# A change to a kernel

A Trainium2 kernel in Tile for eight cores. Each change is traced through the code before it is run; then its result is given, and at the end why.

## The inputs

From the reference program:

~~~python
kernel_name = 'mk_flamingo_gated_d1_seqx_r8_4a3276'
~~~

The reference program's inputs, by name, type and shape, before any split over the cores:

~~~text
x: bfloat16 [8, 128, 256]
ctx_2048: bfloat16 [8, 128, 256]
g_xattn: bfloat16 [1]
g_ffn: bfloat16 [1]
L0_xattn_wq: bfloat16 [256, 256]
L0_xattn_bq: bfloat16 [256]
L0_xattn_wkv: bfloat16 [512, 256]
L0_xattn_bkv: bfloat16 [512]
L0_xattn_wp: bfloat16 [256, 256]
L0_xattn_bp: bfloat16 [256]
L0_ffn_gate_weight: bfloat16 [64, 256]
L0_ffn_Wg: bfloat16 [64, 176, 256]
L0_ffn_Wu: bfloat16 [64, 176, 256]
L0_ffn_Wd: bfloat16 [64, 256, 176]
L0_ffn_Sg: bfloat16 [352, 256]
L0_ffn_Su: bfloat16 [352, 256]
L0_ffn_Sd: bfloat16 [256, 352]
~~~

## The kernel

This version passes the check below.

~~~python
import concourse.bass as bass
from concourse import mybir
ACT = mybir.ActivationFunctionType
ALU = mybir.AluOpType
AX = mybir.AxisListType
F32 = mybir.dt.float32
BF = mybir.dt.bfloat16
MAGIC = 12582912.0
NQ, QW = 4, 64
GROUPS = [list(range(8))]
ALL = ("core_a", "core_b", "hbm")
def input_shard_spec():
    return {
        "x": (ALL, None, None),
        "ctx_2048": (ALL, None, None),
        "L0_ffn_Wg": (ALL, None, None),
        "L0_ffn_Wu": (ALL, None, None),
        "L0_ffn_Wd": (ALL, None, None),
    }
def kernel(tc, ins, outs):
    from contextlib import ExitStack
    with ExitStack() as es:
        _body(es, tc, ins, outs)
def _body(es, tc, ins, outs):
    nc = tc.nc
    V, S, G, T = nc.vector, nc.scalar, nc.gpsimd, nc.tensor
    cp = es.enter_context(tc.tile_pool(name="cp", bufs=1))
    wk = es.enter_context(tc.tile_pool(name="wk", bufs=3))
    pA = es.enter_context(tc.tile_pool(name="pA", bufs=4, space=bass.MemoryType.PSUM))
    pB = es.enter_context(tc.tile_pool(name="pB", bufs=2, space=bass.MemoryType.PSUM))
    pC = es.enter_context(tc.tile_pool(name="pC", bufs=2, space=bass.MemoryType.PSUM))
    ET = mybir.EngineType
    es.enter_context(tc.manual_schedule(engines={ET.PE, ET.Activation, ET.DVE, ET.Pool}))
    def bank(pool, dt=F32):
        return pool.tile([128, 512 if dt == F32 else 1024], dt, tag="bank", name="bank")
    def sb(shape, dt, name):
        return cp.tile(shape, dt, name=name)
    def flat(ap):
        return ap.rearrange("p a b -> p (a b)")
    xall = sb([128, 8, 256], BF, "xall")
    gall = sb([128, 8, 8], BF, "gall")
    yr = [sb([128, 8, QW], BF, f"yr{q}") for q in range(NQ)]
    fall = [sb([128, 8, QW], BF, f"fall{q}") for q in range(NQ)]
    shared = [xall[:], gall[:]] + [t[:] for t in yr + fall]
    def exchange(out, in_, acquire=None, **kw):
        sem = next(slots)
        inc = cc.remote_dma_broadcast_einops(out, in_, remote_sem=sem, **kw)
        cc.wait_inc(sem, inc, acquire=[out if acquire is None else acquire])
    ALLGATHER = dict(repeat="R p f -> S p R f")
    ALLTOALL = dict(rearrange="R p S f -> S p R f")
    x_sb = sb([128, 256], BF, "x_sb")
    nc.sync.dma_start(x_sb[:], ins["x"][0])
    ctx_sb = sb([128, 256], BF, "ctx_sb")
    wq_sb = sb([128, 2, 256], BF, "wq_sb")
    nc.scalar.dma_start(wq_sb[:], ins["L0_xattn_wq"].rearrange("(t p) h -> p t h", p=128))
    nc.sync.dma_start(ctx_sb[:], ins["ctx_2048"][0])
    wkv_sb = sb([128, 4, 256], BF, "wkv_sb")
    wkv_r = ins["L0_xattn_wkv"].rearrange("(t p) h -> p t h", p=128)
    nc.scalar.dma_start(wkv_sb[:, 0:2], wkv_r[:, 0:2])
    nc.sync.dma_start(wkv_sb[:, 2:4], wkv_r[:, 2:4])
    S.preload_act_table_set("natural_log_exp_and_others")
    bkv_b = sb([128, 512], BF, "bkv_b")
    nc.sync.dma_start(bkv_b[:], ins["L0_xattn_bkv"][:].unsqueeze(0).broadcast_to([128, 512]))
    wp_sb = sb([128, 2, 256], BF, "wp_sb")
    nc.sync.dma_start(wp_sb[:], ins["L0_xattn_wp"].rearrange("(t p) h -> p t h", p=128))
    bp_b = sb([128, 256], BF, "bp_b")
    nc.sync.dma_start(bp_b[:], ins["L0_xattn_bp"][:].unsqueeze(0).broadcast_to([128, 256]))
    gate_sb = sb([64, 256], BF, "gate_sb")
    nc.sync.dma_start(gate_sb[:], ins["L0_ffn_gate_weight"][:, :])
    gg = sb([128, 2], BF, "gg")
    nc.sync.dma_start(gg[:, 0:1], ins["g_xattn"][:].unsqueeze(0).broadcast_to([128, 1]))
    nc.sync.dma_start(gg[:, 1:2], ins["g_ffn"][:].unsqueeze(0).broadcast_to([128, 1]))
    bpT = sb([128, 2], BF, "bpT")
    nc.sync.dma_start(bpT[:], ins["L0_xattn_bp"].rearrange("(t p) -> p t", p=128))
    sg_sb = sb([88, 4, 256], BF, "sg_sb")
    su_sb = sb([88, 4, 256], BF, "su_sb")
    sd_sb = sb([128, 2, 352], BF, "sd_sb")
    nc.sync.dma_start(sg_sb[:], ins["L0_ffn_Sg"].rearrange("(t p) h -> p t h", p=88))
    nc.sync.dma_start(su_sb[:], ins["L0_ffn_Su"].rearrange("(t p) h -> p t h", p=88))
    nc.sync.dma_start(sd_sb[:], ins["L0_ffn_Sd"].rearrange("(t p) m -> p t m", p=128))
    wT = {n: sb([128, 2, 1408], BF, "wT" + n) for n in "gu"}
    wdT = [sb([128, 1, 2048], BF, f"wdT{b}") for b in range(2)]
    for n in "gu":
        nc.sync.dma_start_transpose(out=wT[n][:], in_=ins["L0_ffn_W" + n].rearrange("e m h -> (e m) h"))
    wd_r = ins["L0_ffn_Wd"].rearrange("e h m -> (e h) m")
    for b in range(2):
        nc.sync.dma_start_transpose(out=wdT[b][:], in_=wd_r[:, 48 * b : 48 * b + 128])
    ident = sb([128, 128], BF, "ident")
    tri0 = sb([128, 128], BF, "tri0")
    tri = sb([128, 128], BF, "tri")
    G.memset(ident[:], 1.0)
    G.affine_select(out=ident[:], in_=ident[:], compare_op=ALU.is_equal, fill=0.0, base=0,
                    pattern=[[-1, 128]], channel_multiplier=1)
    bq_sb = sb([128, 2], BF, "bq_sb")
    nc.gpsimd.dma_start(bq_sb[:], ins["L0_xattn_bq"].rearrange("(t p) -> p t", p=128))
    iota = sb([128, 96], BF, "iota")
    identf = sb([128, 128], F32, "identf")
    hbuf = [sb([128, 2, 128], BF, f"hbuf{i}") for i in range(3)]
    def pool_constants():
        G.tensor_copy(identf[:], ident[:])
        G.iota(iota[:], pattern=[[1, 96]], base=1, channel_multiplier=0, allow_small_or_imprecise_dtypes=True)
        G.memset(tri0[:], 1.0)
        G.affine_select(out=tri0[:], in_=tri0[:], compare_op=ALU.is_gt, fill=0.0, base=0,
                        pattern=[[1, 128]], channel_multiplier=-1)
        G.tensor_scalar(tri[:], ident[:], -1024.0, None, ALU.mult)
        G.tensor_tensor(tri[:], tri[:], tri0[:], ALU.add)
        for t in hbuf:
            G.memset(t[:], 0.0)
    ones = sb([128, 128], BF, "ones")
    V.memset(ones[:], 1.0)
    avg = sb([128, 128], BF, "avg")
    V.memset(avg[:], 1.0 / 128.0)
    hm = sb([128, 2], F32, "hm")
    V.memset(hm[:, 0:1], 0.0)
    V.memset(hm[:, 1:2], 1.0)
    for g in range(4):
        V.memset(hm[32 * g : 32 * g + 16, 0:1], 1.0)
        V.memset(hm[32 * g : 32 * g + 16, 1:2], 0.0)
    msk = sb([128, 9, 8], BF, "msk")
    V.memset(msk[:, 8], 0.0)
    off = sb([128, 9, 8], BF, "off")
    V.memset(off[:], 1024.0)
    V.memset(off[0:1], 1152.0)
    V.memset(off[:, 8], 0.0)
    eps = sb([128, 1], F32, "eps")
    V.memset(eps[:], 1e-5)
    mg = sb([128, 2], F32, "mg")
    V.memset(mg[:, 0:1], MAGIC)
    V.memset(mg[:, 1:2], -MAGIC)
    vaug = sb([128, 16, 17], BF, "vaug")
    V.memset(vaug[:], 1.0)
    def layer_norm_stats(src, tag):
        st = sb([128, 6], F32, "st" + tag)
        V.bn_stats(st[:], src)
        mv = sb([128, 2], F32, "mv" + tag)
        V.bn_aggr(mv[:], st[:])
        rstd = sb([128, 1], F32, "rstd" + tag)
        S.activation(rstd[:], mv[:, 1:2], ACT.Ln, bias=eps[:])
        S.activation(rstd[:], rstd[:], ACT.Exp, scale=-0.5)
        return mv, rstd
    def w_amax(w, name):
        a = sb([128, 2], F32, name + "_amax")
        V.tensor_reduce(a[:], w[:], AX.X, ALU.max, apply_absolute_value=True)
        return a
    def w_scales(a, name):
        s = sb([128, 2], F32, name + "_s")
        V.tensor_scalar(s[:], a[:], 1.0 / 127.0, 1e-8, ALU.mult, ALU.max)
        inv = sb([128, 2], F32, name + "_inv")
        V.reciprocal(inv[:], s[:])
        return s, inv
    def evac(dst, src, eng):
        if eng is S:
            S.activation(dst, src, ACT.Copy)
        else:
            V.tensor_copy(dst, src)
    def warm(n, w=512, ps=None):
        ps = bank(pA) if ps is None else ps
        for _ in range(n):
            T.matmul(ps[:, 0:w], lhsT=ones[:], rhs=ones[:].unsqueeze(1).broadcast_to([128, w // 128, 128]), start=True, stop=True)
    def transposes(ps, blocks):
        for o, src in blocks:
            p, w = src.shape
            T.transpose(ps[0:w, o : o + p], src, ident[0:p, 0:p])
    warm(6)
    mv, rstd = layer_norm_stats(x_sb[:], "a")
    psct = bank(pC, BF)
    for k in range(2):
        T.transpose(psct[:, k * 128 : (k + 1) * 128], ctx_sb[:, k * 128 : (k + 1) * 128], ident[:])
    pswk = bank(pB, BF)
    transposes(pswk, [((k * 2 + c) * 128, wkv_sb[:, c, k * 128 : (k + 1) * 128]) for k in range(2) for c in range(2)])
    pswv = bank(pB, BF)
    transposes(pswv, [((k * 2 + c) * 128, wkv_sb[:, 2 + c, k * 128 : (k + 1) * 128]) for k in range(2) for c in range(2)])
    warm(2, 256)
    s_wq, inv_wq = w_scales(w_amax(wq_sb, "wq"), "wq")
    xc = sb([128, 256], F32, "xc")
    V.tensor_scalar(xc[:], x_sb[:], mv[:, 0:1], rstd[:], ALU.subtract, ALU.mult)
    wq_t = sb([128, 2, 256], F32, "wq_t")
    wqi = sb([128, 2, 256], BF, "wqi")
    ctxT = sb([128, 2, 128], BF, "ctxT")
    wkT = sb([128, 2, 256], BF, "wkT")
    S.activation(wq_t[:, 0], wq_sb[:, 0], ACT.Identity, scale=inv_wq[:, 0:1], bias=mg[:, 0:1])
    G.tensor_scalar(wq_t[:, 1], wq_sb[:, 1], inv_wq[:, 1:2], MAGIC, ALU.mult, ALU.add)
    S.activation(flat(ctxT[:]), psct[:, 0:256], ACT.Copy)
    S.activation(wqi[:, 0], wq_t[:, 0], ACT.Identity, bias=mg[:, 1:2])
    G.tensor_scalar(wqi[:, 1], wq_t[:, 1], MAGIC, 1.0, ALU.subtract, ALU.mult)
    S.activation(flat(wkT[:]), pswk[:, 0:512], ACT.Copy)
    pool_constants()
    amax = sb([128, 1], F32, "amax1")
    V.tensor_reduce(amax[:], xc[:], AX.X, ALU.max, apply_absolute_value=True)
    s_wq4 = sb([128, 2], F32, "s_wq4")
    V.tensor_scalar(s_wq4[:], s_wq[:], 0.25, None, ALU.mult)
    s1 = sb([128, 1], F32, "s1")
    V.tensor_scalar(s1[:], amax[:], 1.0 / 127.0, 1e-8, ALU.mult, ALU.max)
    inv1 = sb([128, 1], F32, "inv1")
    V.reciprocal(inv1[:], s1[:])
    xt = sb([128, 256], F32, "xt")
    V.tensor_scalar(xt[:], xc[:], inv1[:], MAGIC, ALU.mult, ALU.add)
    bq4 = sb([128, 2], F32, "bq4")
    V.tensor_scalar(bq4[:], bq_sb[:], 0.25, None, ALU.mult)
    xdq = sb([128, 256], BF, "xdq")
    V.tensor_scalar(xdq[:], xt[:], MAGIC, s1[:], ALU.subtract, ALU.mult)
    pswq = bank(pC, BF)
    for c in range(2):
        transposes(pswq, [((k * 2 + c) * 128, wqi[:, c, k * 128 : (k + 1) * 128]) for k in range(2)])
    psk = [bank(pA), bank(pA)]
    def keys(i):
        for c in range(2):
            for k in range(2):
                T.matmul(psk[i][:, c * 128 : (c + 1) * 128], lhsT=wkT[:, k, c * 128 : (c + 1) * 128], rhs=ctxT[:, k, :],
                         start=(k == 0), stop=False)
            T.matmul(psk[i][:, c * 128 : (c + 1) * 128], lhsT=bkv_b[:, c * 128 : (c + 1) * 128], rhs=avg[:],
                     start=False, stop=True)
    wqT = sb([128, 2, 256], BF, "wqT")
    S.activation(flat(wqT[:]), pswq[:, 0:512], ACT.Copy)
    keys(0)
    psxd = bank(pB, BF)
    for k in range(2):
        T.transpose(psxd[:, k * 128 : (k + 1) * 128], xdq[:, k * 128 : (k + 1) * 128], ident[:])
    keys(1)
    k2 = sb([128, 2, 2, 128], BF, "k2")
    psk_v = [t[:, 0:256].rearrange("p (c f) -> p c f", c=2) for t in psk]
    xdqT = sb([128, 2, 128], BF, "xdqT")
    V.tensor_copy(flat(xdqT[:]), psxd[:, 0:256])
    S.activation(k2[:, :, 1], psk_v[1], ACT.Copy, scale=hm[:, 1:2])
    V.tensor_scalar(k2[:, :, 0], psk_v[0], hm[:, 0:1], None, ALU.mult)
    psq = [bank(pA), bank(pA)]
    for c in range(2):
        for k in range(2):
            T.matmul(psq[c][:, 0:128], lhsT=wqT[:, k, c * 128 : (c + 1) * 128], rhs=xdqT[:, k, :], start=(k == 0), stop=(k == 1))
    qT = [sb([128, 128], BF, f"qT{c}") for c in range(2)]
    V.tensor_scalar(qT[0][:], psq[0][:, 0:128], s_wq4[:, 0:1], bq4[:, 0:1], ALU.mult, ALU.add)
    S.activation(qT[1][:], psq[1][:, 0:128], ACT.Identity, scale=s_wq4[:, 1:2], bias=bq4[:, 1:2])
    wvT = sb([128, 2, 256], BF, "wvT")
    S.activation(flat(wvT[:]), pswv[:, 0:512], ACT.Copy)
    warm(4, 256)
    wp_amax = w_amax(wp_sb, "wp")
    pss = [None] * 4
    pst = [None] * 4
    negmax = sb([128, 4, 4], BF, "negmax")
    pT = sb([128, 4, 4, 128], BF, "pT")
    tg = sb([128, 2], F32, "tg")
    for g in range(4):
        pss[g] = bank(pA)
        for c in range(2):
            sl = slice(32 * g, 32 * g + 32)
            T.matmul(pss[g][:, c * 256 : (c + 1) * 256], lhsT=qT[c][sl, :], rhs=k2[sl, c].rearrange("p r f -> p (r f)"),
                     start=True, stop=True)
    psv = bank(pB)
    def scores_t(g, pool):
        pst[g] = bank(pool)
        sl = slice(32 * g, 32 * g + 32)
        for i in range(4):
            c, r = i // 2, i % 2
            T.matmul(pst[g][:, i * 128 : (i + 1) * 128], lhsT=k2[sl, c, r, :], rhs=qT[c][sl, :], start=(i == 0), stop=False)
    scores_t(0, pC)
    scores_t(1, pC)
    scores_t(2, pB)
    def rowmax(g, eng=V):
        eng.tensor_reduce(negmax[:, g], pss[g][:, :].rearrange("p (a b) -> p a b", b=128), AX.X, ALU.max, negate=True)
    def exps(g):
        for i in range(4):
            T.matmul(pst[g][:, i * 128 : (i + 1) * 128], lhsT=negmax[:, g, i : i + 1].broadcast_to([128, 128]), rhs=ident[:],
                     start=False, stop=(i == 3))
        S.activation(pT[:, g].rearrange("p a b -> p (a b)"), pst[g][:, :], ACT.Exp)
    def pv(pso, g):
        for i in range(4):
            h = 8 * (i // 2) + 2 * g + i % 2
            T.matmul(pso[:, h * 17 : (h + 1) * 17], lhsT=pT[:, g, i, :], rhs=vaug[:, h, :], start=True, stop=True)
    s_wp = sb([128, 2], F32, "s_wp")
    inv_wp = sb([128, 2], F32, "inv_wp")
    wp_t = sb([128, 2, 256], F32, "wp_t")
    wpi = sb([128, 2, 256], F32, "wpi")
    gsum = sb([64, 1], F32, "gsum")
    gc = sb([64, 256], F32, "gc")
    S.activation(gc[:], gate_sb[:], ACT.Copy, scale=1.0 / 256.0, accum_out=gsum[:])
    S.activation(gc[:], gate_sb[:], ACT.Identity, scale=-1.0, bias=gsum[:])
    G.tensor_scalar(s_wp[:], wp_amax[:], 1.0 / 127.0, 1e-8, ALU.mult, ALU.max)
    for k in range(2):
        T.matmul(psv[:, 0:256], lhsT=ctxT[:, k, :], rhs=wvT[:, k, :], start=(k == 0), stop=False)
    T.matmul(psv[:, 0:256], lhsT=ident[:], rhs=bkv_b[:, 256:512], start=False, stop=True)
    S.activation(vaug[:, :, 0:16], psv[:, 0:256].rearrange("p (h d) -> p h d", d=16), ACT.Copy)
    rowmax(0)
    exps(0)
    rowmax(1)
    V.reciprocal(inv_wp[:], s_wp[:])
    for c in range(2):
        G.tensor_scalar(wp_t[:, c], wp_sb[:, c], inv_wp[:, c : c + 1], MAGIC, ALU.mult, ALU.add)
    cc = es.enter_context(tc.collective(replica_groups=GROUPS, shared_outs=shared, sems=2 + 2 * NQ))
    slots = iter(cc.sems)
    exps(1)
    scores_t(3, pA)
    rowmax(2)
    exps(2)
    psg = bank(pB)
    for k in range(2):
        T.transpose(psg[:, k * 64 : (k + 1) * 64], gc[:, k * 128 : (k + 1) * 128], identf[0:64, 0:64])
    rowmax(3)
    exps(3)
    psoA = bank(pA)
    pv(psoA, 0)
    pv(psoA, 1)
    pv(psoA, 2)
    for c in range(2):
        V.tensor_scalar(wpi[:, c], wp_t[:, c], MAGIC, s_wp[:, c : c + 1], ALU.subtract, ALU.mult)
    S.activation(tg[:], gg[:], ACT.Exp, scale=2.0)
    gateT = sb([128, 2, 64], F32, "gateT")
    S.activation(flat(gateT[:]), psg[:, 0:128], ACT.Copy, scale=-1.0)
    gate2 = sb([128, 2, 2, 64], BF, "gate2")
    S.activation(gate2[:, :, 0], gateT[:], ACT.Copy)
    pswp = bank(pC)
    def wp_transpose(c):
        for k in range(2):
            T.transpose(pswp[:, (k * 2 + c) * 128 : (k * 2 + c + 1) * 128], wpi[:, c, k * 128 : (k + 1) * 128], identf[:])
    wp_transpose(0)
    psoB = bank(pA)
    pv(psoB, 3)
    wp_transpose(1)
    wpT = sb([128, 2, 256], BF, "wpT")
    S.activation(flat(wpT[:]), pswp[:, :], ACT.Copy)
    psw2 = bank(pC)
    for k in range(2):
        for t in range(2):
            T.matmul(psw2[:, k * 64 : (k + 1) * 64], lhsT=wpi[:, t, k * 128 : (k + 1) * 128], rhs=gateT[:, t],
                     start=(t == 0), stop=(t == 1))
    w2 = sb([128, 2, 2, 64], BF, "w2")
    psw2_v = psw2[:, 0:128].rearrange("p (k e) -> p k e", k=2)
    S.activation(w2[:, :, 0], psw2_v, ACT.Copy)
    psxt = bank(pB, BF)
    for k in range(2):
        T.transpose(psxt[:, k * 128 : (k + 1) * 128], x_sb[:, k * 128 : (k + 1) * 128], ident[:])
    xT = sb([128, 2, 128], BF, "xT")
    S.activation(flat(xT[:]), psxt[:, 0:256], ACT.Copy)
    wbank = bank(pA)
    psxg = bank(pB)
    warm(1, 512, wbank)
    rs = sb([128, 2, 8], F32, "rs")
    o_sb = sb([128, 2, 8, 16], F32, "o_sb")
    so = sb([128, 2], F32, "so")
    def recip(pso, q0, q1):
        o_v = pso[:, 0:272].rearrange("p (c q d) -> p c q d", c=2, d=17)
        V.reciprocal(rs[:, :, q0:q1].unsqueeze(3), o_v[:, :, q0:q1, 16:17])
    def normalise(pso, q0, q1):
        o_v = pso[:, 0:272].rearrange("p (c q d) -> p c q d", c=2, d=17)
        V.tensor_tensor(o_sb[:, :, q0:q1], o_v[:, :, q0:q1, 0:16],
                        rs[:, :, q0:q1].unsqueeze(3).broadcast_to([128, 2, q1 - q0, 16]), ALU.mult)
    def absmax(q0, q1, i):
        V.tensor_reduce(so[:, i : i + 1], o_sb[:, :, q0:q1], AX.XYZ, ALU.max, apply_absolute_value=True)
    recip(psoA, 0, 6)
    V.tensor_tensor(gate2[:, :, 1], gateT[:], gate2[:, :, 0], ALU.subtract)
    normalise(psoA, 0, 6)
    V.tensor_scalar(tg[:], tg[:], 1.0, None, ALU.add)
    recip(psoB, 6, 8)
    absmax(0, 6, 0)
    normalise(psoB, 6, 8)
    V.tensor_scalar(so[:, 0:1], so[:, 0:1], 1e-8 * 127.0, None, ALU.max)
    absmax(6, 8, 1)
    V.reciprocal(tg[:], tg[:])
    V.tensor_scalar(so[:, 0:1], so[:, 0:1], so[:, 1:2], 1.0 / 127.0, ALU.max, ALU.mult)
    V.tensor_scalar(tg[:], tg[:], -2.0, 1.0, ALU.mult, ALU.add)
    invo = sb([128, 1], F32, "invo")
    V.reciprocal(invo[:], so[:, 0:1])
    sotg = sb([128, 1], F32, "sotg")
    V.tensor_tensor(sotg[:], so[:, 0:1], tg[:, 0:1], ALU.mult)
    ot = sb([128, 256], F32, "ot")
    V.tensor_scalar(ot[:], o_sb[:].rearrange("p c q d -> p (c q d)"), invo[:], MAGIC, ALU.mult, ALU.add)
    for n, src in enumerate((xT[:, 0], xT[:, 1], bpT[:, 0:1].broadcast_to([128, 128]), bpT[:, 1:2].broadcast_to([128, 128]))):
        for i in range(2):
            T.matmul(psxg[:, n // 2 * 64 : n // 2 * 64 + 64], lhsT=src, rhs=gate2[:, n % 2, i],
                     start=(n % 2 == 0 and i == 0), stop=(n % 2 == 1 and i == 1))
    swT = {n: sb([128, 2, 352], BF, "swT" + n) for n in "gu"}
    sdT = sb([88, 4, 256], BF, "sdT")
    def prep_s(n, w):
        ps = bank(pB, BF)
        transposes(ps, [(k * 352 + t * 88, w[:, t, k * 128 : (k + 1) * 128]) for k in range(2) for t in range(4)])
        evac(flat(swT[n][:]), ps[:, 0:704], S)
    prep_s("g", sg_sb)
    warm(2, 512, wbank)
    psot = bank(pC)
    for k in range(2):
        T.transpose(psot[:, k * 128 : (k + 1) * 128], ot[:, k * 128 : (k + 1) * 128], identf[:])
    odqT = sb([128, 2, 128], BF, "odqT")
    V.tensor_tensor(w2[:, :, 1], psw2_v, w2[:, :, 0], ALU.subtract)
    xb = sb([128, 256], F32, "xb")
    V.scalar_tensor_tensor(out=xb[:], in0=bp_b[:], scalar=tg[:, 0:1], in1=x_sb[:], op0=ALU.mult, op1=ALU.add)
    V.tensor_scalar(flat(odqT[:]), psot[:, 0:256], MAGIC, None, ALU.subtract)
    xga = sb([128, 64], F32, "xga")
    V.tensor_copy(xga[:], psxg[:, 0:64])
    xg = sb([128, 64], F32, "xg")
    V.scalar_tensor_tensor(out=xg[:], in0=psxg[:, 64:128], scalar=tg[:, 0:1], in1=xga[:], op0=ALU.mult, op1=ALU.add)
    prep_s("u", su_sb)
    psx = bank(pA)
    for k in range(2):
        T.matmul(psx[:, 0:256], lhsT=odqT[:, k, :], rhs=wpT[:, k, :], start=(k == 0), stop=(k == 1))
    psl = bank(pA)
    for k in range(2):
        for i in range(2):
            T.matmul(psl[:, 0:64], lhsT=odqT[:, k, :], rhs=w2[:, k, i], start=(k == 0 and i == 0), stop=(k == 1 and i == 1))
    warm(6, 512, wbank)
    x1 = sb([128, 256], F32, "x1")
    V.scalar_tensor_tensor(out=x1[:], in0=psx[:, 0:256], scalar=sotg[:], in1=xb[:], op0=ALU.mult, op1=ALU.add)
    lgs = sb([128, 64], F32, "lgs")
    V.scalar_tensor_tensor(out=lgs[:], in0=psl[:, 0:64], scalar=sotg[:], in1=xg[:], op0=ALU.mult, op1=ALU.add)
    st2 = sb([128, 6], F32, "st2")
    V.bn_stats(st2[:], x1[:])
    lg = lgs[:].rearrange("p (a b) -> p a b", b=8)
    gm = sb([128, 8], F32, "gm")
    V.tensor_reduce(gm[:], lg, AX.X, ALU.max)
    mv2 = sb([128, 2], F32, "mv2")
    V.bn_aggr(mv2[:], st2[:])
    rstd2 = sb([128, 1], F32, "rstd2")
    S.activation(rstd2[:], mv2[:, 1:2], ACT.Ln, bias=eps[:])
    S.activation(rstd2[:], rstd2[:], ACT.Exp, scale=-0.5)
    g8 = sb([128, 8], F32, "g8")
    V.max(g8[:], gm[:])
    pen = sb([128, 8], F32, "pen")
    V.tensor_scalar(pen[:], gm[:], g8[:, 2:3], -1e30, ALU.is_lt, ALU.mult)
    tmp = sb([128, 8, 8], F32, "tmp")
    V.tensor_tensor(tmp[:], lg, pen[:].unsqueeze(2).broadcast_to([128, 8, 8]), ALU.add)
    nmx = sb([128, 1], F32, "nmx")
    V.tensor_scalar(nmx[:], g8[:, 0:1], rstd2[:], -1.0, ALU.mult, ALU.mult)
    E = sb([128, 64], F32, "E")
    esum = sb([128, 1], F32, "esum")
    S.activation(E[:], lgs[:], ACT.Exp, scale=rstd2[:], bias=nmx[:], accum_out=esum[:])
    S.preload_act_table_set("silu_and_others")
    t8 = sb([128, 8], F32, "t8")
    V.max(t8[:], flat(tmp[:]))
    xnb = sb([128, 256], BF, "xnb")
    V.tensor_scalar(xnb[:], x1[:], mv2[:, 0:1], rstd2[:], ALU.subtract, ALU.mult)
    V.tensor_scalar(E[:], E[:], 1e-30, None, ALU.max)
    gw = sb([128, 8, 8], BF, "gw")
    V.scalar_tensor_tensor(out=flat(gw[:]), in0=flat(tmp[:]), scalar=t8[:, 5:6], in1=E[:], op0=ALU.is_ge, op1=ALU.mult)
    exchange(gall[:], gw[:], **ALLTOALL)
    exchange(xall[:], xnb[:], **ALLGATHER)
    G.affine_select(out=wdT[0][:, 0, :], in_=wdT[0][:, 0, :], compare_op=ALU.is_gt, fill=0.0, base=48,
                    pattern=[[0, 2048]], channel_multiplier=-1)
    psxn = bank(pC, BF)
    for k in range(2):
        T.transpose(psxn[:, k * 128 : (k + 1) * 128], xnb[:, k * 128 : (k + 1) * 128], ident[:])
    xnTb = sb([128, 2, 128], BF, "xnTb")
    V.tensor_copy(flat(xnTb[:]), psxn[:, 0:256])
    tgr = sb([128, 1], F32, "tgr")
    V.reciprocal(tgr[:], esum[:])
    V.tensor_tensor(tgr[:], tgr[:], tg[:, 1:2], ALU.mult)
    warm(1, 512, wbank)
    psg = bank(pB)
    psu = bank(pB)
    def shared_up(ps, n, t):
        for k in range(2):
            T.matmul(ps[0:88, t * 128 : (t + 1) * 128], lhsT=swT[n][:, k, t * 88 : (t + 1) * 88], rhs=xnTb[:, k, :],
                     start=(k == 0), stop=(k == 1))
    for t in range(4):
        shared_up(psg, "g", t)
    for t in range(2):
        shared_up(psu, "u", t)
    hs_g = sb([88, 512], BF, "hs_g")
    S.activation(hs_g[:], psg[0:88, :], ACT.Silu)
    hs = sb([88, 4, 128], BF, "hs")
    wb = sb([128, 2, 4, 8, 2], BF, "wb")
    wv = gall[:].rearrange("p j (h e) -> p h e j", h=2)
    V.tensor_scalar(flat(msk[:, 0:8]), flat(gall[:]), 0.0, None, ALU.is_gt)
    psp = bank(pC)
    T.matmul(psp[:, 0:72], lhsT=avg[:], rhs=flat(off[:]), start=True, stop=False)
    T.matmul(psp[:, 0:72], lhsT=tri[:], rhs=flat(msk[:]), start=False, stop=False)
    for i in range(8):
        n = 8 - i
        T.matmul(psp[:, (i + 1) * 8 : 72].rearrange("p (a b) -> p a b", b=8), lhsT=ones[:],
                 rhs=msk[:, i, :].unsqueeze(1).broadcast_to([128, n, 8]), start=False, stop=(i == 7))
    psp_v = psp[:, 0:64].rearrange("p (j h e) -> p h e j", h=2, e=4)
    for t in range(2, 4):
        shared_up(psu, "u", t)
    psd = bank(pA, BF)
    transposes(psd, [(t * 256 + c * 128, sd_sb[:, c, t * 88 : (t + 1) * 88]) for t in range(4) for c in range(2)])
    evac(flat(sdT[:]), psd[0:88, 0:1024], S)
    lb = sb([128, 2, 4, 8, 2], BF, "lb")
    nn = sb([128, 2, 4, 8], F32, "nn")
    cm = sb([128, 8], F32, "cm")
    def labels(hf):
        V.tensor_copy(lb[:, hf], psp_v[:, hf].unsqueeze(3).broadcast_to([128, 4, 8, 2]))
    sel = sb([128, 2, 3, 8, 128], BF, "sel")
    selw = sb([128, 2, 3, 8, 128], BF, "selw")
    def px(ap):
        return ap.rearrange("p j (s two) -> p j s two", two=2)
    def row(a, b):
        return iota[:, a:b].rearrange("p (s two) -> p s two", two=2).unsqueeze(1).broadcast_to([128, 8, (b - a) // 2, 2])
    def dup(t, hf, e, n):
        return t[:, hf, e].unsqueeze(2).broadcast_to([128, 8, n, 2])
    def last(hf, t, e, col):
        V.tensor_tensor(sel[:, hf, t, :, col], nn[:, hf, e], cm[:, hf * 4 + e : hf * 4 + e + 1].broadcast_to([128, 8]), ALU.is_equal)
    def build(hf, t):
        V.tensor_tensor(px(sel[:, hf, t, :, 0:96]), row(0, 96), dup(lb, hf, t, 48), ALU.is_equal)
        V.tensor_tensor(px(sel[:, hf, t, :, 96:128]), row(32 * t, 32 * t + 32), dup(lb, hf, 3, 16), ALU.is_equal)
        last(hf, t, t, 95)
        if t == 2:
            last(hf, 2, 3, 127)
    def weigh(hf, t):
        V.tensor_tensor(px(selw[:, hf, t, :, 0:96]), px(sel[:, hf, t, :, 0:96]), dup(wb, hf, t, 48), ALU.mult)
        V.tensor_tensor(px(selw[:, hf, t, :, 96:128]), px(sel[:, hf, t, :, 96:128]), dup(wb, hf, 3, 16), ALU.mult)
        V.scalar_tensor_tensor(out=selw[:, hf, t, :, 95], in0=nn[:, hf, t], scalar=96.0, in1=wb[:, hf, t, :, 0],
                               op0=ALU.is_ge, op1=ALU.mult)
        if t == 2:
            V.scalar_tensor_tensor(out=selw[:, hf, 2, :, 127], in0=nn[:, hf, 3], scalar=96.0, in1=wb[:, hf, 3, :, 0],
                                   op0=ALU.is_ge, op1=ALU.mult)
    xgT = sb([128, 2, 2, 3, 128], BF, "xgT")
    pgs = {}
    def gather(hf, t, eng):
        if t == 0:
            pgs[hf] = [bank(pA), bank(pA)]
        for k in range(2):
            for j in range(8):
                T.matmul(pgs[hf][k][:, t * 128 : (t + 1) * 128], lhsT=xall[:, j, k * 128 : (k + 1) * 128],
                         rhs=sel[:, hf, t, j, :], start=(j == 0), stop=(j == 7))
            evac(xgT[:, hf, k, t], pgs[hf][k][:, t * 128 : (t + 1) * 128], eng)
    selT = sb([128, 2, 3, 1024], BF, "selT")
    def sel_transpose(hf, t, eng):
        ps = bank(pB, BF)
        for j in range(8):
            T.transpose(ps[:, j * 128 : (j + 1) * 128], selw[:, hf, t, j, :], ident[:])
        evac(selT[:, hf, t, :], ps[:, :], eng)
    oe = sb([128, 2, 3, 256], BF, "oe")
    psh, hh, hgs = {}, {}, {}
    def up(e):
        hf, e4 = e // 4, e % 4
        psh[e] = bank(pC)
        for i, n in ((0, "g"), (2, "u")):
            for m in range(2):
                for k in range(2):
                    o = e * 176 + m * 48
                    rhs = xgT[:, hf, k, e4, 0:96] if e4 < 3 else xgT[:, hf, k, :, 96:128]
                    dst = psh[e][:, (i + m) * 96 : (i + m + 1) * 96]
                    T.matmul(dst if e4 < 3 else dst.rearrange("p (a b) -> p a b", b=32), lhsT=wT[n][:, k, o : o + 128], rhs=rhs,
                             start=(k == 0), stop=(k == 1))
        hg = wk.tile([128, 192], BF, name="hg", tag="hg")
        S.activation(hg[:], psh[e][:, 0:192], ACT.Silu)
        hgs[e] = hg
    def hidden(e):
        hh[e] = hbuf[e % 3]
        V.tensor_tensor(hh[e][:, :, 0:96], psh[e][:, 192:384].rearrange("p (m s) -> p m s", m=2),
                        hgs[e][:].rearrange("p (m s) -> p m s", m=2), ALU.mult)
    def down(e):
        hf, e4 = e // 4, e % 4
        pse = bank(pA)
        for m in range(2):
            T.matmul(pse[:, 0:256], lhsT=hh[e][:, m, :], rhs=wdT[m][:, 0, e * 256 : (e + 1) * 256], start=(m == 0), stop=(m == 1))
        if e4 < 3:
            S.activation(oe[0:96, hf, e4, :], pse[0:96, 0:256], ACT.Copy)
        else:
            for t in range(3):
                evac(oe[96:128, hf, t, :], pse[32 * t : 32 * t + 32, 0:256], S)
    labels(0)
    V.tensor_scalar(cm[:], psp[:, 64:72], 96.0, None, ALU.max)
    V.tensor_copy(nn[:], psp_v)
    build(0, 0)
    gather(0, 0, S)
    build(0, 1)
    gather(0, 1, S)
    build(0, 2)
    up(0)
    gather(0, 2, S)
    labels(1)
    build(1, 0)
    build(1, 1)
    hidden(0)
    up(1)
    gather(1, 0, S)
    build(1, 2)
    down(0)
    hidden(1)
    V.tensor_copy(wb[:].rearrange("p h e j two -> p (h e) j two")[:, 0:4], wv[:, 0].unsqueeze(3).broadcast_to([128, 4, 8, 2]))
    V.tensor_copy(wb[:].rearrange("p h e j two -> p (h e) j two")[:, 4:8], wv[:, 1].unsqueeze(3).broadcast_to([128, 4, 8, 2]))
    weigh(0, 0)
    up(2)
    gather(1, 1, S)
    down(1)
    hidden(2)
    up(3)
    weigh(0, 1)
    gather(1, 2, S)
    down(2)
    hidden(3)
    V.tensor_tensor(flat(hs[:]), psu[0:88, :], hs_g[:], ALU.mult)
    weigh(0, 2)
    up(4)
    sel_transpose(0, 0, S)
    down(3)
    hidden(4)
    up(5)
    weigh(1, 0)
    sel_transpose(0, 1, V)
    down(4)
    hidden(5)
    up(6)
    weigh(1, 1)
    sel_transpose(0, 2, S)
    down(5)
    hidden(6)
    up(7)
    weigh(1, 2)
    sel_transpose(1, 0, V)
    down(6)
    hidden(7)
    yp = sb([128, NQ, 8, QW], BF, "yp")
    psy = {}
    def combine(q, hf):
        if hf == 0:
            psy[q] = [bank(pA)] * 2 if q < 3 else [bank(pA), bank(pB)]
        for t in range(3):
            for j in range(8):
                T.matmul(psy[q][j // 4][:, j * QW : (j + 1) * QW], lhsT=selT[:, hf, t, j * 128 : (j + 1) * 128],
                         rhs=oe[:, hf, t, q * QW : (q + 1) * QW], start=(hf == 0 and t == 0 and j % (8 if q < 3 else 4) == 0),
                         stop=(hf == 1 and t == 2 and j % (8 if q < 3 else 4) == (7 if q < 3 else 3)))
    def send(q):
        if q < 3:
            evac(yp[:, q].rearrange("p j f -> p (j f)"), psy[q][0][:, :], S)
        else:
            for i, eng in enumerate((V, S)):
                evac(yp[:, q, i * 4 : i * 4 + 4].rearrange("p j f -> p (j f)"), psy[q][i][:, i * 256 : (i + 1) * 256], eng)
        exchange(yr[q][:], yp[:, q], **ALLTOALL)
    fin = sb([128, 256], BF, "fin")
    def final(q):
        psf = bank(pC)
        cs = slice(q * QW, (q + 1) * QW)
        for r in range(8):
            T.matmul(psf[:, 0:QW], lhsT=ident[:], rhs=yr[q][:, r, :], start=(r == 0), stop=(r == 7))
        V.scalar_tensor_tensor(out=fin[:, cs], in0=psf[:, 0:QW], scalar=tgr[:], in1=base[:, cs], op0=ALU.mult, op1=ALU.add)
        exchange(fall[q][:], fin[:, cs], **ALLGATHER)
    def store(q):
        nc.sync.dma_start(outs[0][:, :, q * QW : (q + 1) * QW].rearrange("r p f -> p r f"), fall[q][:])
    combine(0, 0)
    sel_transpose(1, 1, S)
    combine(1, 0)
    down(7)
    sel_transpose(1, 2, V)
    pssh = bank(pC)
    for t in range(4):
        T.matmul(pssh[:, 0:256], lhsT=hs[:, t, :], rhs=sdT[:, t, :], start=(t == 0), stop=(t == 3))
    combine(2, 0)
    combine(3, 0)
    base = sb([128, 256], F32, "base")
    V.scalar_tensor_tensor(out=base[:], in0=pssh[:, 0:256], scalar=tg[:, 1:2], in1=x1[:], op0=ALU.mult, op1=ALU.add)
    for q in range(3):
        combine(q, 1)
        send(q)
    final(0)
    combine(3, 1)
    send(3)
    store(0)
    for q in range(1, 4):
        final(q)
        store(q)
~~~

## The check

Each version is built for the chip and then run in the instruction-level simulator with its race detector on. The run must end, and the outputs must be finite and agree with the reference within bounds. A version can fail by a data race, a semaphore race, a deadlock, NaN or inf, wrong values, a read of memory that it has not written, or a refusal by the build. The simulator fills memory that was never written with NaN and refuses most reads of bytes that still belong to an earlier tile. Tile gives a tile its slot at its first write; tiles of one tag take their slots in the order in which the code first writes them, while other ready work may be reordered; a deadlock over slots is found when the kernel is built.

## Change 1, to the kernel above

~~~diff
--- before.py
+++ after.py
@@ -67,11 +67,6 @@
     nc.sync.dma_start(bp_b[:], ins["L0_xattn_bp"][:].unsqueeze(0).broadcast_to([128, 256]))
     gate_sb = sb([64, 256], BF, "gate_sb")
     nc.sync.dma_start(gate_sb[:], ins["L0_ffn_gate_weight"][:, :])
-    gg = sb([128, 2], BF, "gg")
-    nc.sync.dma_start(gg[:, 0:1], ins["g_xattn"][:].unsqueeze(0).broadcast_to([128, 1]))
-    nc.sync.dma_start(gg[:, 1:2], ins["g_ffn"][:].unsqueeze(0).broadcast_to([128, 1]))
-    bpT = sb([128, 2], BF, "bpT")
-    nc.sync.dma_start(bpT[:], ins["L0_xattn_bp"].rearrange("(t p) -> p t", p=128))
     sg_sb = sb([88, 4, 256], BF, "sg_sb")
     su_sb = sb([88, 4, 256], BF, "su_sb")
     sd_sb = sb([128, 2, 352], BF, "sd_sb")
@@ -93,6 +88,11 @@
                     pattern=[[-1, 128]], channel_multiplier=1)
     bq_sb = sb([128, 2], BF, "bq_sb")
     nc.gpsimd.dma_start(bq_sb[:], ins["L0_xattn_bq"].rearrange("(t p) -> p t", p=128))
+    gg = sb([128, 2], BF, "gg")
+    nc.gpsimd.dma_start(gg[:, 0:1], ins["g_xattn"][:].unsqueeze(0).broadcast_to([128, 1]))
+    nc.gpsimd.dma_start(gg[:, 1:2], ins["g_ffn"][:].unsqueeze(0).broadcast_to([128, 1]))
+    bpT = sb([128, 2], BF, "bpT")
+    nc.gpsimd.dma_start(bpT[:], ins["L0_xattn_bp"].rearrange("(t p) -> p t", p=128))
     iota = sb([128, 96], BF, "iota")
     identf = sb([128, 128], F32, "identf")
     hbuf = [sb([128, 2, 128], BF, f"hbuf{i}") for i in range(3)]
@@ -300,11 +300,16 @@
     pv(psoA, 0)
     pv(psoA, 1)
     pv(psoA, 2)
+    psxt = bank(pB, BF)
+    for k in range(2):
+        T.transpose(psxt[:, k * 128 : (k + 1) * 128], x_sb[:, k * 128 : (k + 1) * 128], ident[:])
+    xT = sb([128, 2, 128], BF, "xT")
     for c in range(2):
         V.tensor_scalar(wpi[:, c], wp_t[:, c], MAGIC, s_wp[:, c : c + 1], ALU.subtract, ALU.mult)
     S.activation(tg[:], gg[:], ACT.Exp, scale=2.0)
     gateT = sb([128, 2, 64], F32, "gateT")
     S.activation(flat(gateT[:]), psg[:, 0:128], ACT.Copy, scale=-1.0)
+    S.activation(flat(xT[:]), psxt[:, 0:256], ACT.Copy)
     gate2 = sb([128, 2, 2, 64], BF, "gate2")
     S.activation(gate2[:, :, 0], gateT[:], ACT.Copy)
     pswp = bank(pC)
@@ -325,13 +330,15 @@
     w2 = sb([128, 2, 2, 64], BF, "w2")
     psw2_v = psw2[:, 0:128].rearrange("p (k e) -> p k e", k=2)
     S.activation(w2[:, :, 0], psw2_v, ACT.Copy)
-    psxt = bank(pB, BF)
-    for k in range(2):
-        T.transpose(psxt[:, k * 128 : (k + 1) * 128], x_sb[:, k * 128 : (k + 1) * 128], ident[:])
-    xT = sb([128, 2, 128], BF, "xT")
-    S.activation(flat(xT[:]), psxt[:, 0:256], ACT.Copy)
     wbank = bank(pA)
-    psxg = bank(pB)
+    swT = {n: sb([128, 2, 352], BF, "swT" + n) for n in "gu"}
+    sdT = sb([88, 4, 256], BF, "sdT")
+    def prep_s(n, w):
+        ps = bank(pB, BF)
+        transposes(ps, [(k * 352 + t * 88, w[:, t, k * 128 : (k + 1) * 128]) for k in range(2) for t in range(4)])
+        evac(flat(swT[n][:]), ps[:, 0:704], S)
+    prep_s("g", sg_sb)
+    prep_s("u", su_sb)
     warm(1, 512, wbank)
     rs = sb([128, 2, 8], F32, "rs")
     o_sb = sb([128, 2, 8, 16], F32, "o_sb")
@@ -346,7 +353,6 @@
     def absmax(q0, q1, i):
         V.tensor_reduce(so[:, i : i + 1], o_sb[:, :, q0:q1], AX.XYZ, ALU.max, apply_absolute_value=True)
     recip(psoA, 0, 6)
-    V.tensor_tensor(gate2[:, :, 1], gateT[:], gate2[:, :, 0], ALU.subtract)
     normalise(psoA, 0, 6)
     V.tensor_scalar(tg[:], tg[:], 1.0, None, ALU.add)
     recip(psoB, 6, 8)
@@ -363,31 +369,24 @@
     V.tensor_tensor(sotg[:], so[:, 0:1], tg[:, 0:1], ALU.mult)
     ot = sb([128, 256], F32, "ot")
     V.tensor_scalar(ot[:], o_sb[:].rearrange("p c q d -> p (c q d)"), invo[:], MAGIC, ALU.mult, ALU.add)
+    psot = bank(pC)
+    for k in range(2):
+        T.transpose(psot[:, k * 128 : (k + 1) * 128], ot[:, k * 128 : (k + 1) * 128], identf[:])
+    psxg = bank(pB)
+    odqT = sb([128, 2, 128], BF, "odqT")
+    V.tensor_tensor(gate2[:, :, 1], gateT[:], gate2[:, :, 0], ALU.subtract)
+    V.tensor_tensor(w2[:, :, 1], psw2_v, w2[:, :, 0], ALU.subtract)
+    xb = sb([128, 256], F32, "xb")
+    V.scalar_tensor_tensor(out=xb[:], in0=bp_b[:], scalar=tg[:, 0:1], in1=x_sb[:], op0=ALU.mult, op1=ALU.add)
+    V.tensor_scalar(flat(odqT[:]), psot[:, 0:256], MAGIC, None, ALU.subtract)
     for n, src in enumerate((xT[:, 0], xT[:, 1], bpT[:, 0:1].broadcast_to([128, 128]), bpT[:, 1:2].broadcast_to([128, 128]))):
         for i in range(2):
             T.matmul(psxg[:, n // 2 * 64 : n // 2 * 64 + 64], lhsT=src, rhs=gate2[:, n % 2, i],
                      start=(n % 2 == 0 and i == 0), stop=(n % 2 == 1 and i == 1))
-    swT = {n: sb([128, 2, 352], BF, "swT" + n) for n in "gu"}
-    sdT = sb([88, 4, 256], BF, "sdT")
-    def prep_s(n, w):
-        ps = bank(pB, BF)
-        transposes(ps, [(k * 352 + t * 88, w[:, t, k * 128 : (k + 1) * 128]) for k in range(2) for t in range(4)])
-        evac(flat(swT[n][:]), ps[:, 0:704], S)
-    prep_s("g", sg_sb)
-    warm(2, 512, wbank)
-    psot = bank(pC)
-    for k in range(2):
-        T.transpose(psot[:, k * 128 : (k + 1) * 128], ot[:, k * 128 : (k + 1) * 128], identf[:])
-    odqT = sb([128, 2, 128], BF, "odqT")
-    V.tensor_tensor(w2[:, :, 1], psw2_v, w2[:, :, 0], ALU.subtract)
-    xb = sb([128, 256], F32, "xb")
-    V.scalar_tensor_tensor(out=xb[:], in0=bp_b[:], scalar=tg[:, 0:1], in1=x_sb[:], op0=ALU.mult, op1=ALU.add)
-    V.tensor_scalar(flat(odqT[:]), psot[:, 0:256], MAGIC, None, ALU.subtract)
     xga = sb([128, 64], F32, "xga")
     V.tensor_copy(xga[:], psxg[:, 0:64])
     xg = sb([128, 64], F32, "xg")
     V.scalar_tensor_tensor(out=xg[:], in0=psxg[:, 64:128], scalar=tg[:, 0:1], in1=xga[:], op0=ALU.mult, op1=ALU.add)
-    prep_s("u", su_sb)
     psx = bank(pA)
     for k in range(2):
         T.matmul(psx[:, 0:256], lhsT=odqT[:, k, :], rhs=wpT[:, k, :], start=(k == 0), stop=(k == 1))
~~~

### Trace

1. The hunks, in order.
 - Hunk 1 drops the sync DMAs into `gg` (two columns) and `bpT`.
 - Hunk 2 re-adds them as `nc.gpsimd.dma_start` after `bq_sb`.
 - Hunk 3 moves the `psxt` bank (pB), its two transposes and the `xT` copy up behind `pv(psoA, 2)`.
 - Hunk 4 moves `swT`, `sdT`, `prep_s` and both `prep_s` calls (pB) ahead of `warm(1, 512, wbank)`, and removes `psxg = bank(pB)` there.
 - Hunk 5 removes the `gate2[:, :, 1]` subtraction from its early place.
 - Hunk 6 puts `psot` (pC) first, then `psxg`, `gate2[:, :, 1]`, `w2[:, :, 1]`, `xb`, `odqT`, then the psxg matmuls; `warm(2, 512, wbank)` and the old `prep_s` calls go.

2. DMAs on the Pool queue. Are the operands legal there? Both tiles are BF, and the sources were loaded uncast from sync, where the Trainium skill's DMA page says no cast is possible; so no dtype changes. SWDGE takes plain copies. Elements: 128 + 128 + 256, beside the 256 of `bq_sb`: 768 two-byte pieces, or about 12 KiB of 16-byte descriptors per side, spread over rings held in a carveout of 16 KiB on each of many partitions. It is small. Pool order is `memset`, `affine_select`, four DMAs, then `G.tensor_scalar(wq_t[:, 1], ...)`; none of the DMAs waits on a computed tile.

3. Who writes `gg` and `bpT` before the first read? `S.activation(tg[:], gg[:], ACT.Exp, scale=2.0)` reads both columns, and the two DMAs write columns 0 and 1 earlier in the code under the same tile. `bpT[:, 0:1].broadcast_to(...)` is read in the psxg matmuls, far later. Tile puts the waits on the completion of the DMAs, so the change of queue does not leave a read unordered.

4. pB, two slots, by first write. `pswk` B, `pswv` A, `psxd` B after the `wkT` copy, `pst[2]` B after `xdqT`, `psv` A after `wvT`. `psg` follows `vaug` (A). New `psxt` needs B: its release is the Exp of `exps(2)`, whose matmuls stand before `psxt` on PE and whose Exp stands before the `xT` copy on ACT. Can `psxt` block its own release? No: every PE and ACT instruction of `exps(2)` precedes it.

5. Onwards in pB. `prep_s("g")` takes A after the `gateT` copy, the only reader of the first `psg`. `prep_s("u")` takes B after the `xT` copy. `psxg` takes A after the evacuation into `swT["g"]`. The later `psg` follows `swT["u"]`, and `psu` follows `xga` and `xg`. On ACT the order is `gateT`, `xT`, `gate2[:, :, 0]`, `wpT`, `w2[:, :, 0]`, `swT g`, `swT u`. Each release precedes in the code what needs it, so no slot cycle exists.

6. Is `prep_s` defined with its inputs? `sg_sb` and `su_sb` come from sync DMAs near the top that wait on nothing computed. `ps` is BF with 1024 columns; offsets reach 352 + 264 + 88 = 704, matching `ps[:, 0:704]`, and all 128 partitions are written since the blocks are [88, 128]. No unwritten byte is read.

7. pC: `pswp`, `psw2`, `psot`. `psot` takes the slot of `pswp` after `wpT`, issued earlier on ACT. `psw2` lives until V reads it in `w2[:, :, 1]`; `psxn` comes afterwards. V order is `ot`, `gate2[:, :, 1]`, `w2[:, :, 1]`, `xb`, `odqT`. PE does the `psot` transposes, needing only `ot`, then psxg, needing `gate2`. Is there a PE–V loop? V's `odqT` waits for `psot`, which PE issues before psxg; psxg waits for `gate2`, which V issues before `odqT`. It closes without a loop.

8. Values. `gate2[:, :, 1]` still subtracts `gate2[:, :, 0]` from `gateT`, both finished on ACT, and `gateT` is not rewritten. The four psxg products keep their starts: columns 0:64 finish (n = 0, 1) before columns 64:128 start (n = 2, 3), so the clearing of written-bits described on the Trainium skill's PSUM page loses no open sum. `xb` reads `tg` after its last update.

9. pA: `psoA`, `psoB`, `wbank`, `psx`, `psl` keep their order. The removed `warm(2, ...)` wrote only `wbank`, which nobody reads; warm(1) remains its first write.

10. The riskiest new access is `psxt` in the bank of `pst[2]`; the earlier `S.activation(pT..., pst[g][:, :], ACT.Exp)` of `exps(2)` closes it. No fault was found, so the forecast is a pass.

Verdict before the run: it passes the check (chance of passing: 91 in 100).

### Result

The version passed the check.

## Why change 1 passed

A near version failed with a data race:

~~~text
concourse.bass_interp.WorkerRaceCondition: Worker process crashed during simulation: 1 (exit code 1), 2 (exit code 1), 3 (exit code 1), 4 (exit code 1), 5 (exit code 1), 6 (exit code 1), 7 (exit code 1), 8 (exit code 1)
[cut]
~~~

From that version to this one:

~~~diff
--- before.py
+++ after.py
@@ -380,12 +380,12 @@
     V.scalar_tensor_tensor(out=xb[:], in0=bp_b[:], scalar=tg[:, 0:1], in1=x_sb[:], op0=ALU.mult, op1=ALU.add)
     V.tensor_scalar(flat(odqT[:]), psot[:, 0:256], MAGIC, None, ALU.subtract)
+    for n, src in enumerate((xT[:, 0], xT[:, 1], bpT[:, 0:1].broadcast_to([128, 128]), bpT[:, 1:2].broadcast_to([128, 128]))):
+        for i in range(2):
+            T.matmul(psxg[:, n // 2 * 64 : n // 2 * 64 + 64], lhsT=src, rhs=gate2[:, n % 2, i],
+                     start=(n % 2 == 0 and i == 0), stop=(n % 2 == 1 and i == 1))
     xga = sb([128, 64], F32, "xga")
     V.tensor_copy(xga[:], psxg[:, 0:64])
     xg = sb([128, 64], F32, "xg")
     V.scalar_tensor_tensor(out=xg[:], in0=psxg[:, 64:128], scalar=tg[:, 0:1], in1=xga[:], op0=ALU.mult, op1=ALU.add)
-    for n, src in enumerate((xT[:, 0], xT[:, 1], bpT[:, 0:1].broadcast_to([128, 128]), bpT[:, 1:2].broadcast_to([128, 128]))):
-        for i in range(2):
-            T.matmul(psxg[:, n // 2 * 64 : n // 2 * 64 + 64], lhsT=src, rhs=gate2[:, n % 2, i],
-                     start=(n % 2 == 0 and i == 0), stop=(n % 2 == 1 and i == 1))
     psx = bank(pA)
     for k in range(2):
~~~

The easiest place to break was the region where `psxg` was re-sited. After the change `psxg = bank(pB)` is first written by the loop `T.matmul(psxg[:, n // 2 * 64 : n // 2 * 64 + 64], ...)`, and only then do `V.tensor_copy(xga[:], psxg[:, 0:64])` and the `xg` line read it. Tile derives the PE-to-DVE wait from that code order. The slot itself becomes free when `swT["g"]` has been evacuated, and the operands `xT`, `bpT` and both halves of `gate2` are all written earlier.

The near version differs only in that loop's place: it stands below `xga` and `xg`. Both reads then precede every write of their own tile, so no written result stands before them to wait for. The run stopped in `WorkerRaceCondition` on all eight workers. The message names no pair; likely it is a DVE read of `psxg` against ACT's evacuation of the earlier `prep_s("g")` tile in that pB bank.

The deciding rule, that a read waits for a write of its tile only if that write is placed before it, follows from Tile's recording of each tile's accesses in code order, and from the code. The message alone says only that there was a race.

The other moves hold too: in the code each pB release, on ACT or on DVE, stands before the reuse that needs it. A chip run is not run.

The trace in hindsight. The forecast was right. Steps 4 and 5 decided the slots: `psxt` after the Exp of `exps(2)`, `psxg` after `swT["g"]`; these two recount correctly, as do 768 pieces, 12 KiB and 704 columns. Step 7 has false words, "needing only `ot`": the `psot` transposes also read `identf` and need the `wpT` copy that frees the slot of `pswp`; no loop follows from these. Step 10 named `psxt` as riskiest, while the near version differs only in the place of the `psxg` loop. Step 8 checked the starts of the loop, and step 5 the reuse after `xga` and `xg`, but no step stated that the loop precedes those two reads. The pass settles the slot and loop doubts for the simulator.

To carry over. When a reordering moves a PSUM tile's allocation and the work around its matmuls, check that the matmuls that write it still stand in the code before each copy or arithmetic line that reads it, besides checking the slot's release.
